# A change to a kernel

A Trainium2 kernel in raw Bass. Each change is traced through the code before it is run; then its result is given, and at the end why.

## The reference

~~~python
import numpy as np
import jax
import jax.numpy as jnp
def _softmax(x, axis=-1):
    return jax.nn.softmax(x, axis=axis)
def _gelu(x):
    return jax.nn.gelu(x, approximate=True)
def _silu(x):
    return jax.nn.silu(x)
def _sigmoid(x):
    return jax.nn.sigmoid(x)
def _layernorm(x, axis=-1, eps=1e-05):
    m = jnp.mean(x, axis=axis, keepdims=True)
    v = jnp.var(x, axis=axis, keepdims=True)
    return (x - m) / jnp.sqrt(v + eps)
def _scatter_add(tgt, idx, src, axis=0):
    return tgt.at[idx].add(src)
def _segment_sum(src, seg, n):
    return jax.ops.segment_sum(src, seg, n)
kernel_name = 'mk_adaln_ffn_d1_seqx_r2_3c370b'
def setup_inputs(seed: int=0):
    np.random.seed(seed)
    _w = jnp.asarray
    def _rec_inputs():
        import jax
        import jax.numpy as jnp
        _rk = jax.random.key(seed)
        x = -0.0003929 + 0.9999 * jax.random.normal(jax.random.fold_in(_rk, 1), (128, 128, 512), jnp.float32)
        _lenS = 128 - jax.random.randint(jax.random.fold_in(_rk, 7), (128,), 0, max(1, 128 // 4) + 1, jnp.int32)
        _lenS2 = 128 - jax.random.randint(jax.random.fold_in(_rk, 8), (128,), 0, max(1, 128 // 4) + 1, jnp.int32)
        itok_B_0_63 = jax.random.randint(jax.random.fold_in(_rk, 11), (128,), 0, 64, jnp.int32)
        return (x, itok_B_0_63)
    x, itok_B_0_63 = _rec_inputs()
    def _L0_cond_setup():
        import jax, jax.numpy as jnp
        import numpy as np
        NUM_CATEGORIES = 64
        INPUT_DIM = 512
        HIDDEN_DIM = 512
        B = 128
        S = 64
        key = jax.random.key(seed)
        kx, kc, kw = jax.random.split(key, 3)
        x = jax.random.normal(kx, (B, S, INPUT_DIM), dtype=jnp.float32)
        cat_ids = jax.random.randint(kc, (B,), 0, NUM_CATEGORIES, dtype=jnp.int32)
        W = 0.02 * jax.random.normal(kw, (NUM_CATEGORIES, INPUT_DIM, HIDDEN_DIM), dtype=jnp.float32)
        b = jnp.zeros((NUM_CATEGORIES, HIDDEN_DIM), dtype=jnp.float32)
        return {'x': x, 'cat_ids': cat_ids, 'W': W, 'b': b}
    _L0_cond_all = _L0_cond_setup()
    _L0_cond_in = {k: v for k, v in _L0_cond_all.items() if k in ('W', 'b')}
    del _L0_cond_all
    def _L0_ffn_setup():
        import jax, jax.numpy as jnp
        import numpy as np
        EPS = 1e-08
        key = jax.random.key(seed)
        kx, kw = jax.random.split(key)
        x = jax.random.normal(kx, (8, 2048, 512), dtype=jnp.float32)
        weight = jax.random.normal(kw, (512, 512), dtype=jnp.float32) * (1.0 / np.sqrt(512))
        return {'x': x, 'weight': weight}
    _L0_ffn_all = _L0_ffn_setup()
    _L0_ffn_in = {k: v for k, v in _L0_ffn_all.items() if k in ('weight',)}
    del _L0_ffn_all
    return {'x': x, 'itok_B_0_63': itok_B_0_63, 'L0_cond_W': _L0_cond_in['W'], 'L0_cond_b': _L0_cond_in['b'], 'L0_ffn_weight': _L0_ffn_in['weight']}
def reference(x, itok_B_0_63, L0_cond_W, L0_cond_b, L0_ffn_weight):
    import jax
    import jax.numpy as jnp
    def _L0_cond_ref(x, cat_ids, W, b):
        import jax, jax.numpy as jnp
        import numpy as np
        NUM_CATEGORIES = 64
        INPUT_DIM = 512
        HIDDEN_DIM = 512
        B = 128
        S = 64
        selected_W = W[cat_ids]
        selected_b = b[cat_ids]
        out = jnp.einsum('bsd,bdh->bsh', x, selected_W) + selected_b[:, None, :]
        return out
    def _L0_ffn_ref(x, weight):
        import jax, jax.numpy as jnp
        import numpy as np
        EPS = 1e-08
        w_scale = jnp.mean(jnp.abs(weight)) + EPS
        u = weight / w_scale
        w_quant = u + jax.lax.stop_gradient(jnp.clip(jnp.round(u), -1.0, 1.0) - u)
        a_scale = jnp.max(jnp.abs(x), axis=-1, keepdims=True) + EPS
        z = jnp.clip(x / a_scale * 127.0, -128.0, 127.0)
        a_quant = z + jax.lax.stop_gradient(jnp.round(z) - z)
        y = jnp.einsum('bsi,oi->bso', a_quant, w_quant)
        y = y * (w_scale * a_scale / 127.0)
        return y
    x = x + _L0_ffn_ref(_L0_cond_ref(x, itok_B_0_63, L0_cond_W, L0_cond_b), L0_ffn_weight)
    return x
_drawn_inputs = setup_inputs
def setup_inputs(seed=0):
    import zlib
    import numpy as np
    out = dict(_drawn_inputs(seed))
    spreads = {'L0_cond_b': (0.0, 0.1)}
    factors = {}
    for name, (base, spread) in spreads.items():
        noise = np.random.default_rng([zlib.crc32(name.encode()), seed]).standard_normal(out[name].shape)
        drawn = base * np.exp(spread * noise) if base else spread * noise
        out[name] = jnp.asarray(drawn.astype(out[name].dtype))
    for name, factor in factors.items():
        out[name] = (out[name] * factor).astype(out[name].dtype)
    return out
~~~

## The kernel

This version passes the check below. Parts that the changes do not touch are left out, as marked.

~~~python
import concourse.bass as bass
from concourse import mybir
from contextlib import ExitStack
F32 = mybir.dt.float32
F32R = mybir.dt.float32r
BF16 = mybir.dt.bfloat16
I32 = mybir.dt.int32
I8 = mybir.dt.int8
ALU = mybir.AluOpType
ACT = mybir.ActivationFunctionType
AX = mybir.AxisListType
P = 128
EPS = 1e-8
LEVELS = 127.0
NEW, W_OFFSET, RAW_OFFSET, CATEGORY, XT_ELEMENT, ROWS_ELEMENT, COLUMNS = 0, 1, 2, 3, 4, 5, 8
SEED_OFFSET, HI_NEW, HI_OFFSET, HI_RAW, HI_OUT, HI_COLUMNS = 0, 1, 2, 3, 4, 8
CAT_COLUMNS = 4
def adaln_ffn(nc, x, x_t, itok, cond_wb, ffn_t, out):
    B, S, D = x.shape
    C, _, W_ROW = cond_wb.shape
    O, KD = D, D // P
    KH = ffn_t.shape[1] // O
    H, W_FREE = KH * P, KD * KH * P
    assert B == P and S == P and W_ROW == W_FREE + H
    U = 8
    W_RING, XT_RING, Q_RING, STAT_RING = 4, 4, 4, 4
    COND_BANKS, PS_RING = 4, 2
    LO_AHEAD, HI_AHEAD, W_AHEAD, XT_AHEAD, ROWS_AHEAD = 3, 4, 6, 5, 1
    X_AHEAD, SEED_AHEAD, T_BEHIND, Y_BEHIND, STORE_BEHIND = 2, 3, 2, 3, 4
    PIECES = 2
    PIECE = W_FREE // PIECES
    BUSY, BUSY_BEHIND = 20, 4
    ctx = ExitStack()
    with ctx:
        def sb(name, shape, dt=F32):
            return ctx.enter_context(nc.sbuf_tensor("sb_" + name, shape, dt))
        def sem(name):
            return ctx.enter_context(nc.semaphore(name))
        w_raw = sb("w_raw", [P, W_RING * W_ROW])
        w_hi = sb("w_hi", [P, W_RING * W_FREE], F32R)
        w_lo = sb("w_lo", [P, W_RING * W_FREE], F32R)
        x_rows = sb("x_rows", [P, U, D])
        xT_raw = sb("xT_raw", [P, XT_RING, D])
        xT_hi = sb("xT_hi", [P, XT_RING, D], F32R)
        xT_lo = sb("xT_lo", [P, XT_RING, D], F32R)
        a_rounded = sb("a_rounded", [P, Q_RING, H], I8)
        aT = sb("aT", [P, Q_RING, H], BF16)
        absmax = sb("absmax", [P, STAT_RING])
        a_step = sb("a_step", [P, STAT_RING])
        a_inv = sb("a_inv", [P, STAT_RING])
        y_scale = sb("y_scale", [P, STAT_RING])
        ident = sb("ident", [P, P])
        ones = sb("ones", [P, P])
        zeros = sb("zeros", [P, H], BF16)
        free_index = sb("free_index", [P, P])
        part_index = sb("part_index", [P, 1])
        cat_row_i = sb("cat_row_i", [P, B], I32)
        cat_col_i = sb("cat_col_i", [P, 1], I32)
        cat_row = sb("cat_row", [P, B])
# ... lines 60 to 77 left out
        cat_col_bf = sb("cat_col_bf", [P, 1], BF16)
        part_index_bf = sb("part_index_bf", [P, 1], BF16)
        n_cats_below = sb("n_cats_below", [P, 1], I32)
        slots = sb("slots", [P, 1], I32)
        w_offset_col = sb("w_offset_col", [P, 1], BF16)
        raw_offset_col = sb("raw_offset_col", [P, 1], BF16)
        table = sb("table", [1, B + W_AHEAD, COLUMNS], I32)
        act_table = sb("act_table", [1, B + HI_AHEAD + STORE_BEHIND, HI_COLUMNS], I32)
        ffn_raw = sb("ffn_raw", [P, KH * O])
        ffn_abs = sb("ffn_abs", [P, KH * O], BF16)
        ffn_sum = sb("ffn_sum", [P, 1])
        w_scale = sb("w_scale", [P, 1])
        w_step = sb("w_step", [P, 1])
        half_up = sb("half_up", [P, 1])
        half_down = sb("half_down", [P, 1])
        ffn_minus = sb("ffn_minus", [P, KH * O], BF16)
        ffnT = sb("ffnT", [P, KH, O], BF16)
        marks = sb("marks", [P, 1])
        def ps(name, dt=F32, n=512):
            return ctx.enter_context(nc.psum_tensor("ps_" + name, [P, n], dt))
        cond_ps = [ps(f"cond{n}") for n in range(COND_BANKS)]
        y_ps = [ps(f"y{n}") for n in range(PS_RING)]
        aT_ps = [ps(f"aT{n}") for n in range(PS_RING)]
        last_halves = (y_ps[(B - 1) % PS_RING], cond_ps[0])
        cat_row_loaded = sem("cat_row_loaded")
        cat_col_loaded = sem("cat_col_loaded")
        ffn_loaded = sem("ffn_loaded")
        w0_loaded = [sem(f"w0_loaded{k}") for k in range(KD)]
        bias0_loaded = sem("bias0_loaded")
        xT_loaded = [sem(f"xT_loaded{n}") for n in range(XT_RING)]
        rows_loaded = [sem(f"rows_loaded{n}") for n in range(U)]
        w_loaded = [sem(f"w_loaded{n}") for n in range(U)]
        w_half_loaded = [sem(f"w_half_loaded{n}") for n in range(U)]
        stored = [sem(f"stored{n}") for n in range(U)]
        consts_done = sem("consts_done")
        start_dve = sem("start_dve")
        first_cat_loaded = sem("first_cat_loaded")
        first_there = sem("first_there")
        next_there = sem("next_there")
        firsts_there = sem("firsts_there")
# ... lines 118 to 143 left out
        cond_mm_done = sem("cond_mm_done")
        absmax_done = sem("absmax_done")
        a_step_done = sem("a_step_done")
        a_inv_done = sem("a_inv_done")
        y_scale_done = sem("y_scale_done")
        a_rounded_done = sem("a_rounded_done")
        aT_done = sem("aT_done")
        aT_moved = sem("aT_moved")
        y_mm_done = sem("y_mm_done")
        y_done = sem("y_done")
        block = ctx.enter_context(nc.Block())
        def row_of(eng, step, first, n):
            _, values = nc.values_load_multi_w_load_instructions(
                table[0:1, bass.ds(step, 1), first:first + n].rearrange("a s c -> a (s c)"),
                engines=[eng.engine], skip_runtime_bounds_check_because=
                "the table's entries are clamped or ranks among 128 when it is computed")
            return values
        def bounded(eng, value, most):
            return nc.s_assert_within(value, 0, most, skip_runtime_bounds_check_because=
                                      "the table's entries are clamped categories, ranks and slots")
        def w_slot(eng, step):
            new, offset = row_of(eng, step, NEW, 2)
            return bounded(eng, new, 1), bounded(eng, offset, (W_RING - 1) * W_FREE)
        def w_raw_slot(eng, step):
            new, offset, raw = row_of(eng, step, NEW, 3)
            return (bounded(eng, new, 1), bounded(eng, offset, (W_RING - 1) * W_FREE),
                    bounded(eng, raw, (W_RING - 1) * W_ROW))
        def over_steps(eng, body):
            for u in range(U):
                body(0, u, True, False)
            with eng.Fori(1, B // U - 1) as group:
                r0 = eng.snap(group * U)
                for u in range(U):
                    body(r0, u, False, False)
            for u in range(U):
                body(B - U, u, False, True)
        def xT_landed(step, n):
            return (step - n) * (16 // XT_RING) + 16
        def rows_landed(step, n):
            return (step - n) * (16 // U) + 16
        def w_landed(step, n):
            return (step - n) * (16 // U) + (0 if n == 0 else 16)
        @block.sync
        def _(sp):
            sp.dma_start(first_cat_i[:, :], itok[0:1].rearrange("(a b) -> a b", a=1)).then_inc(first_cat_loaded, 16)
            sp.dma_start(cat_row_i[:, :], itok.rearrange("(a b) -> a b", a=1).to_broadcast([P, B])).then_inc(cat_row_loaded, 16)
            sp.dma_start(xT_raw[:, 0, :], x_t[0, :, :]).then_inc(xT_loaded[0], 16)
            sp.dma_start(cat_col_i[:, :], itok.rearrange("(p a) -> p a", a=1)).then_inc(cat_col_loaded, 16)
            def load_xT(element, n):
                sp.dma_start(xT_raw[:, n, :],
                             x_t[bass.ds(element, 1), :, :].rearrange("a p f -> (a p) f")).then_inc(xT_loaded[n], 16)
            def load_rows(element, n):
                sp.dma_start(x_rows[:, n, :],
                             x[bass.ds(element, 1), :, :].rearrange("a s d -> (a s) d")).then_inc(rows_loaded[n], 16)
            def load_w(new, _, raw, category, n, freed):
                new = bounded(sp, new, 1)
                raw = bounded(sp, raw, (W_RING - 1) * W_ROW)
                category = bounded(sp, category, C - 1)
                with sp.If(new > 0):
                    if freed is not None:
                        sp.wait_ge(w_lo_done, freed * PIECES)
                        sp.sem_inc(raw_freed, 1)
                        sp.wait_ge(bias_seeded, freed)
                    sp.dma_start(w_raw[:, bass.ds(raw, PIECE)],
                                 cond_wb[bass.ds(category, 1), :, 0:PIECE].rearrange("c p f -> (c p) f"),
                                 ).then_inc(w_half_loaded[n], 16)
                    sp.dma_start(w_raw[:, bass.ds(raw + PIECE, W_ROW - PIECE)],
                                 cond_wb[bass.ds(category, 1), :, PIECE:W_ROW].rearrange("c p f -> (c p) f"),
                                 ).then_inc(w_loaded[n], 16)
                with sp.Else():
                    sp.sem_inc(w_half_loaded[n], 16)
                    sp.sem_inc(w_loaded[n], 16)
# ... lines 216 to 224 left out
                         cond_wb[bass.ds(category, 1), :, W_FREE:W_ROW].rearrange("c p f -> (c p) f")).then_inc(bias0_loaded, 16)
            sp.wait_ge(next_there, 1)
            _, (element,) = nc.values_load_multi_w_load_instructions(
                next_element[0:1, 0:1], engines=[sp.engine], skip_runtime_bounds_check_because="an element among 128")
            load_xT(bounded(sp, element, B - 1), 1)
            sp.dma_start(ffn_raw[:, :], ffn_t[:, :]).then_inc(ffn_loaded, 16)
            sp.dma_start(x_rows[:, 0, :], x[0, :, :]).then_inc(rows_loaded[0], 16)
            def xT_of(row):
                (element,) = row_of(sp, row, XT_ELEMENT, 1)
                return bounded(sp, element, B - 1)
            sp.wait_ge(elements_done, 3)
            for step in range(2, XT_RING):
                load_xT(xT_of(step + W_AHEAD - XT_AHEAD), step)
            sp.wait_ge(table_done, 1)
            for step in range(1, W_RING):
                load_w(*row_of(sp, step, NEW, 4), step, None)
            for step in range(W_RING, W_AHEAD):
# ... lines 242 to 248 left out
                if ahead >= XT_RING:
                    sp.wait_ge(x_lo_done, ahead - XT_RING + 1)
                    load_xT(bounded(sp, row[XT_ELEMENT], B - 1), ahead % XT_RING)
            def body(r0, u, first, last):
                r = r0 + u
                row = row_of(sp, r + W_AHEAD, NEW, ROWS_ELEMENT + 1)
                if not last or u + XT_AHEAD < U:
                    sp.wait_ge(x_lo_done, r + XT_AHEAD - XT_RING + 1)
                    load_xT(bounded(sp, row[XT_ELEMENT], B - 1), (u + XT_AHEAD) % XT_RING)
                if not last or u + ROWS_AHEAD < U:
                    n = (u + ROWS_AHEAD) % U
                    if not first or u + ROWS_AHEAD >= U:
                        sp.wait_ge(stored[n], rows_landed(r + ROWS_AHEAD - U, n))
                    load_rows(bounded(sp, row[ROWS_ELEMENT], B - 1), n)
                if not last or u + W_AHEAD < U:
                    load_w(*row[0:4], (u + W_AHEAD) % U, r + W_AHEAD - W_RING)
            over_steps(sp, body)
            elements = []
            for step in range(B - STORE_BEHIND, B):
                _, (element,) = nc.values_load_multi_w_load_instructions(
                    act_table[0:1, step + HI_AHEAD + STORE_BEHIND:step + HI_AHEAD + STORE_BEHIND + 1,
                              HI_OUT:HI_OUT + 1].rearrange("a s c -> a (s c)"),
                    engines=[sp.engine], skip_runtime_bounds_check_because="an element among 128")
                elements.append(bounded(sp, element, B - 1))
            for step in range(B - STORE_BEHIND, B):
                element = elements[step - B + STORE_BEHIND]
                for half in range(2 if step == B - 1 else 1):
                    first, end = (half * O // 2, (half + 1) * O // 2) if step == B - 1 else (0, O)
                    sp.wait_ge(y_done, step + 1 + half)
                    sp.dma_start(out[bass.ds(element, 1), :, first:end].rearrange("a s o -> (a s) o"),
                                 x_rows[:, step % U, first:end]).then_inc(stored[step % U], 16)
            for n in range(U):
                sp.wait_ge(stored[n], 16 * (B // U) + (16 if n == U - 1 else 0))
        @block.gpsimd
        def _(pool):
            pool.memset(zeros[:, :], 0.0).then_inc(consts_done, 1)
            pool.iota(free_index[:, :], [[1, P]], base=0, channel_multiplier=0,
                      allow_small_or_imprecise_dtypes=True).then_inc(consts_done, 1)
            pool.iota(part_index[:, :], [[1, 1]], base=0, channel_multiplier=1,
                      allow_small_or_imprecise_dtypes=True).then_inc(consts_done, 1)
            pool.memset(ident[:, :], 1.0).then_inc(consts_done, 1)
            pool.wait_ge(consts_done, 4)
            pool.affine_select(out=ident[:, :], in_=ident[:, :], compare_op=ALU.is_equal, fill=0.0,
                               base=0, pattern=[[-1, P]], channel_multiplier=1).then_inc(consts_done, 1)
            pool.memset(table[:, :, :], 0).then_inc(consts_done, 1)
            pool.memset(act_table[:, :, :], 0).then_inc(consts_done, 1)
            pool.memset(ones[:, :], 1.0).then_inc(consts_done, 1)
            def split_x_high(step, n):
                m = n % XT_RING
                pool.wait_ge(xT_loaded[m], xT_landed(step, m))
                pool.sem_inc(x_taken, 1)
                pool.tensor_copy(xT_hi[:, m, :], xT_raw[:, m, :]).then_inc(x_hi_done, 1)
            def split_x_low(step, n):
                m = n % XT_RING
                pool.wait_ge(x_hi_done, step + 1)
                pool.tensor_tensor(xT_lo[:, m, :], xT_raw[:, m, :], xT_hi[:, m, :].bitcast(F32),
                                   ALU.subtract).then_inc(x_lo_done, 1)
            split_x_high(0, 0)
            split_x_low(0, 0)
            for k in range(0, KD, 2):
                pool.wait_ge(w0_hi_done, k + 1)
                pool.tensor_tensor(w_lo[:, k * H:(k + 1) * H], w_raw[:, k * H:(k + 1) * H],
                                   w_hi[:, k * H:(k + 1) * H].bitcast(F32), ALU.subtract).then_inc(w0_lo_pool_done, 1)
# ... lines 312 to 315 left out
            def body(r0, u, first, last):
                r = r0 + u
                pool.wait_ge(cond_mm_done, r + 1)
                if not last or u + X_AHEAD < U:
                    split_x_low(r + X_AHEAD, (u + X_AHEAD) % U)
                s = u % STAT_RING
                if first and u == 0:
                    pool.wait_ge(ffn_scaled, 1)
                pool.wait_ge(absmax_done, r + 1)
                pool.sem_inc(absmax_taken, 1)
                pool.tensor_scalar(y_scale[:, s:s + 1], absmax[:, s:s + 1], EPS, w_step[:, 0:1],
                                   ALU.add, ALU.mult).then_inc(y_scale_done, 1)
                if not last or u + X_AHEAD + 1 < U:
                    split_x_high(r + X_AHEAD + 1, (u + X_AHEAD + 1) % U)
            over_steps(pool, body)
        @block.scalar
        def _(act):
            def act_row(step):
                _, (seeded, new, offset, raw, element) = nc.values_load_multi_w_load_instructions(
                    act_table[0:1, bass.ds(step, 1), 0:HI_OUT + 1].rearrange("a s c -> a (s c)"),
                    engines=[act.engine], skip_runtime_bounds_check_because=
                    "the table's entries are flags, places in rings, and elements among 128, when it is computed")
                return (bounded(act, seeded, (W_RING - 1) * W_ROW), bounded(act, new, 1),
                        bounded(act, offset, (W_RING - 1) * W_FREE), bounded(act, raw, (W_RING - 1) * W_ROW),
                        bounded(act, element, B - 1))
            def seed(raw, n):
                act.activation(cond_ps[n % COND_BANKS][:, :], w_raw[:, bass.ds(raw + W_FREE, H)],
                               ACT.Copy).then_inc(bias_seeded, 1)
            def split_high(new, offset, raw, step, n):
                with act.If(new > 0):
                    for piece in range(PIECES):
                        act.wait_ge((w_half_loaded[n], w_loaded[n])[piece], w_landed(step, n))
                        at = offset + piece * PIECE
                        act.activation(w_hi[:, bass.ds(at, PIECE)], w_raw[:, bass.ds(raw + piece * PIECE, PIECE)],
                                       ACT.Copy).then_inc(w_hi_done, 1)
                with act.Else():
                    if type(step) is not int or step > 1:
                        act.wait_ge(w_hi_done, (step - 1) * PIECES)
                    act.sem_inc(w_hi_done, PIECES)
            act.wait_ge(consts_done, 1)
            act.activation(marks[:, 0:1], zeros[:, 0:1], ACT.Abs)
            def w0_high(k):
                act.wait_ge(w0_loaded[k], 16)
                act.activation(w_hi[:, k * H:(k + 1) * H], w_raw[:, k * H:(k + 1) * H],
                               ACT.Copy).then_inc(w0_hi_done, 1)
            for k in range(KD):
                w0_high(k)
            act.wait_ge(consts_done, 7)
            act.wait_ge(elements_mm_done, 1)
            for column, behind in ((XT_ELEMENT, W_AHEAD - XT_AHEAD), (ROWS_ELEMENT, W_AHEAD - ROWS_AHEAD)):
                act.activation(table[:, behind:behind + B, column], y_ps[1][0:1, 0:B],
                               ACT.Copy).then_inc(elements_done, 1)
            act.activation(act_table[:, HI_AHEAD + STORE_BEHIND:HI_AHEAD + STORE_BEHIND + B, HI_OUT], y_ps[1][0:1, 0:B],
                           ACT.Copy).then_inc(elements_done, 1)
            act.wait_ge(table_done, 1)
            for step in range(1, SEED_AHEAD):
# ... lines 372 to 374 left out
                if step == 1:
                    act.wait_ge(banks_opened, COND_BANKS - 2)
                    act.wait_ge(bias0_loaded, 16)
                seed(seeded, step)
# ... lines 379 to 381 left out
            act.activation(act_table[:, HI_AHEAD - SEED_AHEAD:HI_AHEAD - SEED_AHEAD + B, SEED_OFFSET], table[:, 0:B, RAW_OFFSET],
                           ACT.Copy).then_inc(act_table_done, 1)
            act.activation(act_table[:, 0:B, HI_NEW:HI_RAW + 1], table[:, 0:B, NEW:RAW_OFFSET + 1],
                           ACT.Copy).then_inc(act_table_done, 1)
            act.wait_ge(act_table_done, 2)
            for step in range(1, HI_AHEAD):
                _, new, offset, raw, _ = act_row(step)
                split_high(new, offset, raw, step, step)
            def store(element, step, n):
                act.wait_ge(y_done, step + 1)
                act.dma_start(out[bass.ds(element, 1), :, :].rearrange("a s o -> (a s) o"),
                              x_rows[:, n, :]).then_inc(stored[n], 16)
            def move(step, n, first):
                act.wait_ge(aT_done, step + 1)
                if not first or n >= Q_RING:
                    act.wait_ge(y_mm_done, step - Q_RING + 1)
                packed = aT_ps[n % PS_RING][:, 0:P].bitcast(I8)
                act.activation(aT[:, n % Q_RING, :].rearrange("p (k s) -> p k s", k=KH),
                               packed.rearrange("p (s k) -> p k s", k=KH), ACT.Copy).then_inc(aT_moved, 1)
            def body(r0, u, first, last):
                r = r0 + u
                seeded, new, offset, raw, element = act_row(r + HI_AHEAD)
                if not last or u + SEED_AHEAD < U:
                    n = (u + SEED_AHEAD) % U
                    act.wait_ge(w_loaded[n], w_landed(r + SEED_AHEAD, n))
                    if first and u + SEED_AHEAD == COND_BANKS - 1:
                        act.wait_ge(banks_opened, COND_BANKS - 1)
                    if not first or u + SEED_AHEAD >= COND_BANKS:
                        act.wait_ge(a_rounded_done, r + SEED_AHEAD - COND_BANKS + 1)
                    seed(seeded, n)
                if not first or u >= T_BEHIND:
                    move(r - T_BEHIND, (u - T_BEHIND) % U, first)
                if not first or u >= Q_RING:
                    act.wait_ge(aT_done, r - Q_RING + 1)
                act.wait_ge(a_inv_done, r + 1)
                act.activation(a_rounded[:, u % Q_RING, :], cond_ps[u % COND_BANKS][:, :], ACT.Copy,
                               scale=a_inv[:, u % STAT_RING:u % STAT_RING + 1]).then_inc(a_rounded_done, 1)
                if not first or u >= STORE_BEHIND:
                    store(element, r - STORE_BEHIND, (u - STORE_BEHIND) % U)
                if last and u == U - 1:
                    for n in range(U - T_BEHIND, U):
                        move(B - U + n, n, False)
                if not last or u + HI_AHEAD < U:
                    split_high(new, offset, raw, r + HI_AHEAD, (u + HI_AHEAD) % U)
            over_steps(act, body)
        @block.vector
        def _(dve):
            begun = [0]
            def begin(instruction):
                begun[0] += 1
                instruction.then_inc(start_dve, 1)
            def done():
                dve.wait_ge(start_dve, begun[0])
# ... lines 435 to 437 left out
            begin(dve.tensor_scalar(cat_row[:, :], cat_row_i[:, :], 0.0, float(C - 1), ALU.max, ALU.min))
            dve.wait_ge(consts_done, 5)
            done()
            begin(dve.scalar_tensor_tensor(key_base[:, :], cat_row[:, :], float(B), free_index[:, :], ALU.mult, ALU.add))
# ... lines 442 to 463 left out
            def w0_low(k):
                dve.wait_ge(w0_hi_done, k + 1)
                dve.tensor_tensor(w_lo[:, k * H:(k + 1) * H], w_raw[:, k * H:(k + 1) * H],
                                  w_hi[:, k * H:(k + 1) * H].bitcast(F32), ALU.subtract).then_inc(w0_lo_done, 1)
# ... lines 468 to 477 left out
            dve.wait_ge(table_mm_done, 1)
            dve.wait_ge(consts_done, 6)
            dve.tensor_copy(table[:, 0:B, 0:CAT_COLUMNS],
                            cond_ps[COND_BANKS - 1][0:1, :].rearrange("a (b c) -> a b c", c=CAT_COLUMNS)).then_inc(table_done, 1)
            w0_low(3)
            def split_low(new, offset, raw, step):
                with dve.If(new > 0):
                    for piece in range(PIECES):
                        at = offset + piece * PIECE
                        dve.wait_ge(w_hi_done, (step - 1) * PIECES + piece + 1)
                        dve.tensor_tensor(w_lo[:, bass.ds(at, PIECE)], w_raw[:, bass.ds(raw + piece * PIECE, PIECE)],
                                          w_hi[:, bass.ds(at, PIECE)].bitcast(F32), ALU.subtract).then_inc(w_lo_done, 1)
                with dve.Else():
                    if type(step) is not int or step > 1:
                        dve.wait_ge(w_lo_done, (step - 1) * PIECES)
                    dve.sem_inc(w_lo_done, PIECES)
            dve.wait_ge(table_done, 1)
            split_low(*w_raw_slot(dve, 1), 1)
            def ternary_begin():
                dve.wait_ge(ffn_sum_mm_done, 1)
                begin(dve.tensor_scalar(w_scale[:, :], y_ps[0][:, 8:9], 1.0 / (O * H), EPS, ALU.mult, ALU.add))
                done()
                begin(dve.tensor_scalar(half_up[:, :], w_scale[:, :], 0.5, None, ALU.mult))
                begin(dve.tensor_scalar(half_down[:, :], w_scale[:, :], -0.5, None, ALU.mult))
                dve.tensor_scalar(w_step[:, :], w_scale[:, :], 1.0 / LEVELS, None, ALU.mult).then_inc(ffn_scaled, 1)
                done()
                dve.tensor_scalar(ffn_minus[:, :], ffn_raw[:, :], half_down[:, 0:1], None,
                                  ALU.is_lt).then_inc(ffn_minus_done, 1)
            def ternary_end():
                dve.wait_ge(ffn_minus_done, 1)
                dve.scalar_tensor_tensor(ffnT[:, :, :].rearrange("p k o -> p (k o)"), ffn_raw[:, :], half_up[:, 0:1],
                                         ffn_minus[:, :], ALU.is_gt, ALU.subtract).then_inc(ffn_ternary, 1)
            def result(step, n):
                s = n % STAT_RING
                dve.wait_ge(y_mm_done, step + 1)
                dve.wait_ge(y_scale_done, step + 1)
                dve.wait_ge(rows_loaded[n], rows_landed(step, n))
                dve.scalar_tensor_tensor(x_rows[:, n, :], y_ps[n % PS_RING][:, :], y_scale[:, s:s + 1],
                                         x_rows[:, n, :], ALU.mult, ALU.add).then_inc(y_done, 1)
            def body(r0, u, first, last):
                r = r0 + u
                s = u % STAT_RING
                if not last and not (first and u == 0) or last and u + LO_AHEAD < U:
                    new, offset, raw = w_raw_slot(dve, r + LO_AHEAD)
                dve.wait_ge(cond_mm_done, r + 1)
                if first and u == 0:
                    dve.wait_ge(bias0_loaded, 16)
                    dve.tensor_tensor(cond_ps[0][:, :], cond_ps[0][:, :], w_raw[:, W_FREE:W_ROW], ALU.add).then_inc(bias0_added, 1)
                    dve.wait_ge(bias0_added, 1)
                dve.tensor_reduce(absmax[:, s:s + 1], cond_ps[u % COND_BANKS][:, :], AX.X, ALU.max,
                                  apply_absolute_value=True).then_inc(absmax_done, 1)
                dve.wait_ge(absmax_done, r + 1)
                dve.tensor_scalar(a_step[:, s:s + 1], absmax[:, s:s + 1], EPS, 1.0 / LEVELS,
                                  ALU.add, ALU.mult).then_inc(a_step_done, 1)
                dve.wait_ge(a_step_done, r + 1)
                dve.reciprocal(a_inv[:, s:s + 1], a_step[:, s:s + 1]).then_inc(a_inv_done, 1)
                if first and u == 0:
                    for step in range(2, LO_AHEAD):
                        split_low(*w_raw_slot(dve, step), step)
                    ternary_begin()
                    new, offset, raw = w_raw_slot(dve, LO_AHEAD)
                elif first and u == 1:
                    ternary_end()
                elif not first or u >= Y_BEHIND:
                    result(r - Y_BEHIND, (u - Y_BEHIND) % U)
                if not last or u + LO_AHEAD < U:
                    split_low(new, offset, raw, r + LO_AHEAD)
            over_steps(dve, body)
            for u in range(U - Y_BEHIND, U - 1):
                result(B - U + u, u)
            dve.wait_ge(y_scale_done, B)
            dve.wait_ge(rows_loaded[U - 1], rows_landed(B - 1, U - 1))
            s = (B - 1) % STAT_RING
            for half in range(2):
                dve.wait_ge(y_mm_done, B + half)
                dve.scalar_tensor_tensor(x_rows[:, U - 1, half * O // 2:(half + 1) * O // 2], last_halves[half][:, 0:O // 2],
                                         y_scale[:, s:s + 1], x_rows[:, U - 1, half * O // 2:(half + 1) * O // 2],
                                         ALU.mult, ALU.add).then_inc(y_done, 1)
        @block.tensor
        def _(pe):
            def open_bank(n):
                pe.matmul(cond_ps[n][:, :], zeros[:, 0:P], zeros[:, :], start=True, stop=True,
                          skip_group_check=True).then_inc(banks_opened, 1)
            pe.wait_ge(consts_done, 1)
            for n in range(1, COND_BANKS - 1):
                open_bank(n)
            for _ in range(BUSY):
                pe.matmul(cond_ps[0][:, :], zeros[:, 0:P], zeros[:, :], start=True, stop=True)
            pe.wait_ge(placed, 1)
            pe.matmul(y_ps[1][0:1, 0:B], part_index_bf[:, 0:1], place[:, :], start=True, stop=True).then_inc(elements_mm_done, 1)
            table_ps = cond_ps[COND_BANKS - 1][0:1, :].rearrange("a (b c) -> a b c", c=CAT_COLUMNS)
            pe.wait_ge(firsts_there, 1)
            pe.matmul(y_ps[0][:, 0:1], later_cat[:, :], is_first[:, :], start=True, stop=True).then_inc(counts_mm_done, 1)
            pe.matmul(table_ps[:, :, NEW], is_first[:, 0:1], place[:, :], start=True, stop=False, skip_group_check=True)
            pe.matmul(table_ps[:, :, CATEGORY], cat_col_bf[:, 0:1], place[:, :], start=False, stop=False, skip_group_check=True)
            def rest_of_table():
                pe.wait_ge(offsets_there, 1)
                pe.matmul(table_ps[:, :, W_OFFSET], w_offset_col[:, 0:1], place[:, :], start=False, stop=False, skip_group_check=True)
                pe.matmul(table_ps[:, :, RAW_OFFSET], raw_offset_col[:, 0:1], place[:, :], start=False, stop=True,
                          skip_group_check=True).then_inc(table_mm_done, 1)
            for _ in range(BUSY_BEHIND):
                pe.matmul(cond_ps[0][:, :], zeros[:, 0:P], zeros[:, :], start=True, stop=True)
            rest_of_table()
            def second_product(step, n, first):
                pe.wait_ge(aT_moved, step + 1)
                if first and n == 0:
                    pe.wait_ge(ffn_ternary, 1)
                if not first or n >= PS_RING:
                    pe.wait_ge(y_done, step - PS_RING + 1)
                for k in range(KH):
                    last_mm = pe.matmul(y_ps[n % PS_RING][:, :], aT[:, n % Q_RING, k * P:(k + 1) * P],
                                        ffnT[:, k, :], start=(k == 0), stop=(k == KH - 1))
                last_mm.then_inc(y_mm_done, 1)
            def a_transpose(step, n, first):
                pe.wait_ge(a_rounded_done, step + 1)
                if first and n == 0:
                    pe.wait_ge(consts_done, 5)
                if not first or n >= PS_RING:
                    pe.wait_ge(aT_moved, step - PS_RING + 1)
                pe.transpose(aT_ps[n % PS_RING][:, 0:P], a_rounded[:, n % Q_RING, :].bitcast(F32),
                             ident[:, :]).then_inc(aT_done, 1)
            def body(r0, u, first, last):
                r = r0 + u
                start = first and u == 0
                if start:
                    offset = 0
                else:
                    _, offset = w_slot(pe, r)
                pe.wait_ge(x_lo_done, r + 1)
                if not start:
                    pe.wait_ge(bias_seeded, r)
                n = u % XT_RING
                for k in range(KD):
                    if start:
                        pe.wait_ge((w0_lo_pool_done, w0_lo_done)[k % 2], k // 2 + 1)
                    elif k * PIECES % KD == 0:
                        pe.wait_ge(w_lo_done, (r - 1) * PIECES + k * PIECES // KD + 1)
                    x_hi_k = xT_hi[:, n, k * P:(k + 1) * P]
                    x_lo_k = xT_lo[:, n, k * P:(k + 1) * P]
                    w_hi_k = w_hi[:, bass.ds(offset + k * H, H)]
                    w_lo_k = w_lo[:, bass.ds(offset + k * H, H)]
                    ps_cond = cond_ps[u % COND_BANKS][:, :]
                    pe.matmul(ps_cond, x_hi_k, w_hi_k, start=(start and k == 0), stop=False, skip_group_check=True)
                    pe.matmul(ps_cond, x_hi_k, w_lo_k, start=False, stop=False, skip_group_check=True)
                    last_mm = pe.matmul(ps_cond, x_lo_k, w_hi_k, start=False, stop=(k == KD - 1), skip_group_check=True)
                last_mm.then_inc(cond_mm_done, 1)
                if start:
                    pe.wait_ge(table_done, 1)
                    open_bank(COND_BANKS - 1)
                if first and u == 1:
                    pe.wait_ge(ffn_summed, 1)
                    pe.wait_ge(consts_done, 8)
                    pe.matmul(y_ps[0][:, 8:9], ones[:, :], ffn_sum[:, :], start=True, stop=True).then_inc(ffn_sum_mm_done, 1)
                if not first or u >= T_BEHIND:
                    a_transpose(r - T_BEHIND, (u - T_BEHIND) % U, first)
                if not first or u >= Y_BEHIND:
                    second_product(r - Y_BEHIND, (u - Y_BEHIND) % U, first)
                if last and u == U - 1:
                    a_transpose(r - 1, u - 1, False)
                    second_product(r - 2, u - 2, False)
                    a_transpose(r, u, False)
                    second_product(r - 1, u - 1, False)
                    pe.wait_ge(aT_moved, r + 1)
                    pe.wait_ge(y_done, r - PS_RING + 1)
                    for half in range(2):
                        for k in range(KH):
                            last_mm = pe.matmul(last_halves[half][:, 0:O // 2], aT[:, u % Q_RING, k * P:(k + 1) * P],
                                                ffnT[:, k, half * O // 2:(half + 1) * O // 2], start=(k == 0), stop=(k == KH - 1))
                        last_mm.then_inc(y_mm_done, 1)
            over_steps(pe, body)
def kernel(x, itok_B_0_63, L0_cond_W, L0_cond_b, L0_ffn_weight):
# ... lines 649 to 652 left out
    x, w, ffn = np.asarray(x), np.asarray(L0_cond_W), np.asarray(L0_ffn_weight)
    B, S, D = x.shape
    C, _, H = w.shape
    O = ffn.shape[0]
    x_t = x.reshape(B, S, D // P, P).transpose(0, 3, 2, 1).reshape(B, P, D // P * S)
    w_rows = w.reshape(C, D // P, P, H).transpose(0, 2, 1, 3).reshape(C, P, D // P * H)
    b_rows = np.broadcast_to(np.asarray(L0_cond_b)[:, None, :], (C, P, H))
    wb_rows = np.concatenate([w_rows, b_rows], axis=2)
    ffn_rows = ffn.T.reshape(P, H // P * O)
    arrays, args = {}, []
    given = {"x": x, "x_t": x_t, "itok": itok_B_0_63, "cond_wb": wb_rows, "ffn_t": ffn_rows}
    for name, a in given.items():
        a = np.ascontiguousarray(a)
        arrays[name] = a
        args.append(nc.dram_tensor(name, a.shape, mybir.dt.from_np(a.dtype), kind="ExternalInput").ap())
    out = nc.dram_tensor("out", x.shape, mybir.dt.float32, kind="ExternalOutput").ap()
# ... lines 669 to 671 left out
~~~

## The check

Each version is built for the chip and then run in the instruction-level simulator with its race detector on. The run must end, and the outputs must be finite and agree with the reference within bounds. A version can fail by a data race, a semaphore race, a deadlock, NaN or inf, wrong values, a read of memory that it has not written, or a refusal by the build. The simulator fills memory that was never written with NaN and refuses most reads of bytes that still belong to an earlier tile.

## Change 1, to the kernel above

~~~diff
--- before.py
+++ after.py
@@ -6,6 +6,7 @@
 BF16 = mybir.dt.bfloat16
 I32 = mybir.dt.int32
 I8 = mybir.dt.int8
+I16 = mybir.dt.int16
 ALU = mybir.AluOpType
 ACT = mybir.ActivationFunctionType
 AX = mybir.AxisListType
@@ -24,9 +25,9 @@
     assert B == P and S == P and W_ROW == W_FREE + H
     U = 8
     W_RING, XT_RING, Q_RING, STAT_RING = 4, 4, 4, 4
-    COND_BANKS, PS_RING = 4, 2
-    LO_AHEAD, HI_AHEAD, W_AHEAD, XT_AHEAD, ROWS_AHEAD = 3, 4, 6, 5, 1
-    X_AHEAD, SEED_AHEAD, T_BEHIND, Y_BEHIND, STORE_BEHIND = 2, 3, 2, 3, 4
+    COND_BANKS, PS_RING = 4, 4
+    LO_AHEAD, HI_AHEAD, W_AHEAD, XT_AHEAD = 3, 4, 6, 5
+    X_AHEAD, SEED_AHEAD, T_BEHIND, MOVE_BEHIND, Y_BEHIND, STORE_BEHIND, ROWS_BEHIND = 2, 3, 1, 4, 5, 6, 2
     PIECES = 2
     PIECE = W_FREE // PIECES
     BUSY, BUSY_BEHIND = 20, 4
@@ -44,11 +45,12 @@
         xT_hi = sb("xT_hi", [P, XT_RING, D], F32R)
         xT_lo = sb("xT_lo", [P, XT_RING, D], F32R)
         a_rounded = sb("a_rounded", [P, Q_RING, H], I8)
+        a_pairs = sb("a_pairs", [P, Q_RING, H], I8)
         aT = sb("aT", [P, Q_RING, H], BF16)
         absmax = sb("absmax", [P, STAT_RING])
         a_step = sb("a_step", [P, STAT_RING])
         a_inv = sb("a_inv", [P, STAT_RING])
-        y_scale = sb("y_scale", [P, STAT_RING])
+        y_scale = sb("y_scale", [P, U])
         ident = sb("ident", [P, P])
         ones = sb("ones", [P, P])
         zeros = sb("zeros", [P, H], BF16)
@@ -81,7 +83,7 @@
         slots = sb("slots", [P, 1], I32)
         w_offset_col = sb("w_offset_col", [P, 1], BF16)
         raw_offset_col = sb("raw_offset_col", [P, 1], BF16)
-        table = sb("table", [1, B + W_AHEAD, COLUMNS], I32)
+        table = sb("table", [1, B + W_AHEAD + ROWS_BEHIND, COLUMNS], I32)
         act_table = sb("act_table", [1, B + HI_AHEAD + STORE_BEHIND, HI_COLUMNS], I32)
         ffn_raw = sb("ffn_raw", [P, KH * O])
         ffn_abs = sb("ffn_abs", [P, KH * O], BF16)
@@ -97,7 +99,6 @@
             return ctx.enter_context(nc.psum_tensor("ps_" + name, [P, n], dt))
         cond_ps = [ps(f"cond{n}") for n in range(COND_BANKS)]
         y_ps = [ps(f"y{n}") for n in range(PS_RING)]
-        aT_ps = [ps(f"aT{n}") for n in range(PS_RING)]
         last_halves = (y_ps[(B - 1) % PS_RING], cond_ps[0])
         cat_row_loaded = sem("cat_row_loaded")
         cat_col_loaded = sem("cat_col_loaded")
@@ -108,6 +109,7 @@
         rows_loaded = [sem(f"rows_loaded{n}") for n in range(U)]
         w_loaded = [sem(f"w_loaded{n}") for n in range(U)]
         w_half_loaded = [sem(f"w_half_loaded{n}") for n in range(U)]
+        pairs_landed = [sem(f"pairs_landed{n}") for n in range(Q_RING)]
         stored = [sem(f"stored{n}") for n in range(U)]
         consts_done = sem("consts_done")
         start_dve = sem("start_dve")
@@ -147,7 +149,8 @@
         a_inv_done = sem("a_inv_done")
         y_scale_done = sem("y_scale_done")
         a_rounded_done = sem("a_rounded_done")
-        aT_done = sem("aT_done")
+        rounded_taken = sem("rounded_taken")
+        pairs_freed = sem("pairs_freed")
         aT_moved = sem("aT_moved")
         y_mm_done = sem("y_mm_done")
         y_done = sem("y_done")
@@ -181,6 +184,8 @@
             return (step - n) * (16 // XT_RING) + 16
         def rows_landed(step, n):
             return (step - n) * (16 // U) + 16
+        def pairs_there(step, n):
+            return (step - n) * (16 // Q_RING) + 16
         def w_landed(step, n):
             return (step - n) * (16 // U) + (0 if n == 0 else 16)
         @block.sync
@@ -228,7 +233,12 @@
                 next_element[0:1, 0:1], engines=[sp.engine], skip_runtime_bounds_check_because="an element among 128")
             load_xT(bounded(sp, element, B - 1), 1)
             sp.dma_start(ffn_raw[:, :], ffn_t[:, :]).then_inc(ffn_loaded, 16)
-            sp.dma_start(x_rows[:, 0, :], x[0, :, :]).then_inc(rows_loaded[0], 16)
+            def transpose_pairs(step, n):
+                q = n % Q_RING
+                sp.wait_ge(a_rounded_done, step + 1)
+                sp.sem_inc(rounded_taken, 1)
+                sp.dma_start_transpose(a_pairs[:, q, :].bitcast(I16).rearrange("p (b s) -> p b s", s=S),
+                                       a_rounded[:, q, :].bitcast(I16)).then_inc(pairs_landed[q], 16)
             def xT_of(row):
                 (element,) = row_of(sp, row, XT_ELEMENT, 1)
                 return bounded(sp, element, B - 1)
@@ -252,17 +262,29 @@
             def body(r0, u, first, last):
                 r = r0 + u
                 row = row_of(sp, r + W_AHEAD, NEW, ROWS_ELEMENT + 1)
+                if not first or u >= T_BEHIND:
+                    if not first or u - T_BEHIND >= Q_RING:
+                        sp.wait_ge(aT_moved, r - T_BEHIND - Q_RING + 1)
+                        sp.sem_inc(pairs_freed, 1)
+                    transpose_pairs(r - T_BEHIND, (u - T_BEHIND) % U)
                 if not last or u + XT_AHEAD < U:
                     sp.wait_ge(x_lo_done, r + XT_AHEAD - XT_RING + 1)
                     load_xT(bounded(sp, row[XT_ELEMENT], B - 1), (u + XT_AHEAD) % XT_RING)
-                if not last or u + ROWS_AHEAD < U:
-                    n = (u + ROWS_AHEAD) % U
-                    if not first or u + ROWS_AHEAD >= U:
-                        sp.wait_ge(stored[n], rows_landed(r + ROWS_AHEAD - U, n))
+                if not first or u >= ROWS_BEHIND:
+                    n = (u - ROWS_BEHIND) % U
+                    if not first:
+                        sp.wait_ge(stored[n], rows_landed(r - ROWS_BEHIND - U, n))
                     load_rows(bounded(sp, row[ROWS_ELEMENT], B - 1), n)
                 if not last or u + W_AHEAD < U:
                     load_w(*row[0:4], (u + W_AHEAD) % U, r + W_AHEAD - W_RING)
             over_steps(sp, body)
+            for step in range(B - ROWS_BEHIND, B):
+                (element,) = row_of(sp, step + W_AHEAD + ROWS_BEHIND, ROWS_ELEMENT, 1)
+                sp.wait_ge(stored[step % U], rows_landed(step - U, step % U))
+                load_rows(bounded(sp, element, B - 1), step % U)
+            for step in range(B - T_BEHIND, B):
+                sp.wait_ge(aT_moved, step - Q_RING + 1)
+                transpose_pairs(step, step % U)
             elements = []
             for step in range(B - STORE_BEHIND, B):
                 _, (element,) = nc.values_load_multi_w_load_instructions(
@@ -323,7 +345,7 @@
                     pool.wait_ge(ffn_scaled, 1)
                 pool.wait_ge(absmax_done, r + 1)
                 pool.sem_inc(absmax_taken, 1)
-                pool.tensor_scalar(y_scale[:, s:s + 1], absmax[:, s:s + 1], EPS, w_step[:, 0:1],
+                pool.tensor_scalar(y_scale[:, u:u + 1], absmax[:, s:s + 1], EPS, w_step[:, 0:1],
                                    ALU.add, ALU.mult).then_inc(y_scale_done, 1)
                 if not last or u + X_AHEAD + 1 < U:
                     split_x_high(r + X_AHEAD + 1, (u + X_AHEAD + 1) % U)
@@ -362,7 +384,7 @@
                 w0_high(k)
             act.wait_ge(consts_done, 7)
             act.wait_ge(elements_mm_done, 1)
-            for column, behind in ((XT_ELEMENT, W_AHEAD - XT_AHEAD), (ROWS_ELEMENT, W_AHEAD - ROWS_AHEAD)):
+            for column, behind in ((XT_ELEMENT, W_AHEAD - XT_AHEAD), (ROWS_ELEMENT, W_AHEAD + ROWS_BEHIND)):
                 act.activation(table[:, behind:behind + B, column], y_ps[1][0:1, 0:B],
                                ACT.Copy).then_inc(elements_done, 1)
             act.activation(act_table[:, HI_AHEAD + STORE_BEHIND:HI_AHEAD + STORE_BEHIND + B, HI_OUT], y_ps[1][0:1, 0:B],
@@ -392,12 +414,12 @@
                 act.dma_start(out[bass.ds(element, 1), :, :].rearrange("a s o -> (a s) o"),
                               x_rows[:, n, :]).then_inc(stored[n], 16)
             def move(step, n, first):
-                act.wait_ge(aT_done, step + 1)
+                act.wait_ge(pairs_landed[n % Q_RING], pairs_there(step, n % Q_RING))
                 if not first or n >= Q_RING:
                     act.wait_ge(y_mm_done, step - Q_RING + 1)
-                packed = aT_ps[n % PS_RING][:, 0:P].bitcast(I8)
-                act.activation(aT[:, n % Q_RING, :].rearrange("p (k s) -> p k s", k=KH),
-                               packed.rearrange("p (s k) -> p k s", k=KH), ACT.Copy).then_inc(aT_moved, 1)
+                act.activation(aT[:, n % Q_RING, :].rearrange("p (b t s) -> p b t s", t=2, s=S),
+                               a_pairs[:, n % Q_RING, :].rearrange("p (b s t) -> p b t s", t=2, s=S),
+                               ACT.Copy).then_inc(aT_moved, 1)
             def body(r0, u, first, last):
                 r = r0 + u
                 seeded, new, offset, raw, element = act_row(r + HI_AHEAD)
@@ -409,17 +431,15 @@
                     if not first or u + SEED_AHEAD >= COND_BANKS:
                         act.wait_ge(a_rounded_done, r + SEED_AHEAD - COND_BANKS + 1)
                     seed(seeded, n)
-                if not first or u >= T_BEHIND:
-                    move(r - T_BEHIND, (u - T_BEHIND) % U, first)
-                if not first or u >= Q_RING:
-                    act.wait_ge(aT_done, r - Q_RING + 1)
+                if not first or u >= MOVE_BEHIND:
+                    move(r - MOVE_BEHIND, (u - MOVE_BEHIND) % U, first)
                 act.wait_ge(a_inv_done, r + 1)
                 act.activation(a_rounded[:, u % Q_RING, :], cond_ps[u % COND_BANKS][:, :], ACT.Copy,
                                scale=a_inv[:, u % STAT_RING:u % STAT_RING + 1]).then_inc(a_rounded_done, 1)
                 if not first or u >= STORE_BEHIND:
                     store(element, r - STORE_BEHIND, (u - STORE_BEHIND) % U)
                 if last and u == U - 1:
-                    for n in range(U - T_BEHIND, U):
+                    for n in range(U - MOVE_BEHIND, U):
                         move(B - U + n, n, False)
                 if not last or u + HI_AHEAD < U:
                     split_high(new, offset, raw, r + HI_AHEAD, (u + HI_AHEAD) % U)
@@ -508,11 +528,10 @@
                 dve.scalar_tensor_tensor(ffnT[:, :, :].rearrange("p k o -> p (k o)"), ffn_raw[:, :], half_up[:, 0:1],
                                          ffn_minus[:, :], ALU.is_gt, ALU.subtract).then_inc(ffn_ternary, 1)
             def result(step, n):
-                s = n % STAT_RING
                 dve.wait_ge(y_mm_done, step + 1)
                 dve.wait_ge(y_scale_done, step + 1)
                 dve.wait_ge(rows_loaded[n], rows_landed(step, n))
-                dve.scalar_tensor_tensor(x_rows[:, n, :], y_ps[n % PS_RING][:, :], y_scale[:, s:s + 1],
+                dve.scalar_tensor_tensor(x_rows[:, n, :], y_ps[n % PS_RING][:, :], y_scale[:, n:n + 1],
                                          x_rows[:, n, :], ALU.mult, ALU.add).then_inc(y_done, 1)
             def body(r0, u, first, last):
                 r = r0 + u
@@ -547,7 +566,7 @@
                 result(B - U + u, u)
             dve.wait_ge(y_scale_done, B)
             dve.wait_ge(rows_loaded[U - 1], rows_landed(B - 1, U - 1))
-            s = (B - 1) % STAT_RING
+            s = U - 1
             for half in range(2):
                 dve.wait_ge(y_mm_done, B + half)
                 dve.scalar_tensor_tensor(x_rows[:, U - 1, half * O // 2:(half + 1) * O // 2], last_halves[half][:, 0:O // 2],
@@ -588,14 +607,6 @@
                     last_mm = pe.matmul(y_ps[n % PS_RING][:, :], aT[:, n % Q_RING, k * P:(k + 1) * P],
                                         ffnT[:, k, :], start=(k == 0), stop=(k == KH - 1))
                 last_mm.then_inc(y_mm_done, 1)
-            def a_transpose(step, n, first):
-                pe.wait_ge(a_rounded_done, step + 1)
-                if first and n == 0:
-                    pe.wait_ge(consts_done, 5)
-                if not first or n >= PS_RING:
-                    pe.wait_ge(aT_moved, step - PS_RING + 1)
-                pe.transpose(aT_ps[n % PS_RING][:, 0:P], a_rounded[:, n % Q_RING, :].bitcast(F32),
-                             ident[:, :]).then_inc(aT_done, 1)
             def body(r0, u, first, last):
                 r = r0 + u
                 start = first and u == 0
@@ -628,15 +639,11 @@
                     pe.wait_ge(ffn_summed, 1)
                     pe.wait_ge(consts_done, 8)
                     pe.matmul(y_ps[0][:, 8:9], ones[:, :], ffn_sum[:, :], start=True, stop=True).then_inc(ffn_sum_mm_done, 1)
-                if not first or u >= T_BEHIND:
-                    a_transpose(r - T_BEHIND, (u - T_BEHIND) % U, first)
                 if not first or u >= Y_BEHIND:
                     second_product(r - Y_BEHIND, (u - Y_BEHIND) % U, first)
                 if last and u == U - 1:
-                    a_transpose(r - 1, u - 1, False)
-                    second_product(r - 2, u - 2, False)
-                    a_transpose(r, u, False)
-                    second_product(r - 1, u - 1, False)
+                    for behind in range(Y_BEHIND - 1, 0, -1):
+                        second_product(r - behind, u - behind, False)
                     pe.wait_ge(aT_moved, r + 1)
                     pe.wait_ge(y_done, r - PS_RING + 1)
                     for half in range(2):
@@ -658,7 +665,7 @@
     w_rows = w.reshape(C, D // P, P, H).transpose(0, 2, 1, 3).reshape(C, P, D // P * H)
     b_rows = np.broadcast_to(np.asarray(L0_cond_b)[:, None, :], (C, P, H))
     wb_rows = np.concatenate([w_rows, b_rows], axis=2)
-    ffn_rows = ffn.T.reshape(P, H // P * O)
+    ffn_rows = ffn.T.reshape(H // (2 * P), P, 2, O).transpose(1, 0, 2, 3).reshape(P, H // P * O)
     arrays, args = {}, []
     given = {"x": x, "x_t": x_t, "itok": itok_B_0_63, "cond_wb": wb_rows, "ffn_t": ffn_rows}
     for name, a in given.items():
~~~

### Trace

1. Hunks in order.
- `I16` is added.
- Constants: `PS_RING` 4, `T_BEHIND` 1, `MOVE_BEHIND` 4, `Y_BEHIND` 5, `STORE_BEHIND` 6, `ROWS_BEHIND` 2; `ROWS_AHEAD` goes.
- New `a_pairs` [128, 4, 512] int8; `y_scale` gets 8 columns.
- `table` gets 136 rows; `act_table` 138.
- `aT_ps` goes; PSUM holds 4 `cond_ps` and 4 `y_ps`.
- Semaphores: `pairs_landed[0..3]`, `rounded_taken`, `pairs_freed` come; `aT_done` goes.
- `pairs_there` is added.
- SP: the early load of `x_rows[:, 0]` goes; `transpose_pairs` is added; the body transposes step r-1 and loads rows of step r-2; two tail loops follow.
- Pool writes `y_scale[:, u]`.
- ACT: `ROWS_ELEMENT` column shifts by 8; `move` reads `a_pairs`; the wait on `aT_done` before the `a_rounded` write goes.
- DVE reads `y_scale[:, n]`.
- PE: `a_transpose` goes; the tail runs four `second_product`.
- Host: new layout of `ffn_rows`.

2. Space and legality. PSUM: 4 + 4 banks of 512 fp32 fill the 8 banks. SBUF grows by 2048 bytes for `a_pairs`, 16 for `y_scale`, 64 for each table; the total cannot be formed, because declarations are left out. The Trainium skill, "DMA: Bandwidth & Descriptors", asks of a DMA transpose an HWDGE queue, an SBUF destination, a 2-byte dtype (it names bf16 and fp16), partitions in multiples of 16 and 32-byte alignment. SP issues it, the source is [128, 256] int16, slots are 512 bytes apart. Whether the builder takes int16 or a 3-D destination, the Trainium skill does not say; this stays a risk. All transposes come from SP, one stream.

3. Layout. Block b of the transpose gives `a_pairs[p, b, s]` = pair 128b+p of row s, so byte t is h = 256b+2p+t. `move` writes `aT` as (b t s), so k = 2b+t. The host gives `ffn_rows[p, b, t, o]` = `ffn.T[256b+2p+t, o]`. The contraction indices agree.

4. Is `a_rounded` overwritten while its transpose reads it? The wait `aT_done >= r-3` is gone. For r=4, ACT runs `move(0)` first, which waits `pairs_landed[0] >= 16`: the transpose of step 0 is complete before slot 0 is rewritten. For r=12: `pairs_there(8, 0)` = 48, the third transpose in slot 0. `MOVE_BEHIND` = `Q_RING` closes it.

5. `a_pairs` reuse. SP in body r=5 waits `aT_moved >= 1` before transposing step 4 into slot 0; `move(0)` comes in ACT body 4, which does not need that transpose. The tail, step 127, waits `aT_moved >= 124`, met by `move(123)` in ACT body 127. This wait also puts each increment of `pairs_landed[q]` after the earlier wait on it, so one DMA per semaphore is in flight.

6. Row table in the body. ACT writes element j to row j+8. SP body r reads row r+6, which holds element r-2, the step `load_rows` wants. Body 2 loads step 0 and replaces the removed prologue load. Body 127 reads row 133, element 125. `rows_landed(0, 0)` = 16 still counts the first load. The wait on `stored[n]`: r=8, n=6 gives `rows_landed(-2, 6)` = 0, right, since slot 6 is fresh; r=10, n=0 gives 16, the store of step 0 in ACT body 6.

7. Row table in the tail. For step 126 the row is 126+6+2 = 134, holding element 126; for 127 row 135, the last of 136. The waits are `rows_landed(118, 6)` = 240, the 15th store in slot 6, from ACT body 124, and 240 in slot 7, from ACT body 125. Neither store needs a tail load or the last transpose. DVE waits `rows_landed(126, 6)` = 256, the 16th load. Counts match.

8. Does SP's tail order lock? ACT body 127 needs `move(123)`, then writes `a_rounded` 127, stores step 121 after `y_done >= 122`, then moves 124 to 127. `result(121)` is in DVE body 126, after `second_product(121)` in PE body 126. SP transposes 127 after `a_rounded_done >= 128`, then stores 122 to 127. PE's tail: step 123 needs `aT_moved >= 124`, `y_done >= 120`; step 126 needs `y_done >= 123`; the halves need `y_done >= 124`, `result(123)` in DVE's tail. `move(127)` waits `y_mm_done >= 124`, from step 123. Every wait has an earlier producer. Final `stored` counts stay 256, and 272 for slot 7.

9. Cycles in the steady state. ACT body r: seed(r+3), move(r-4), round r after `a_inv` r, store(r-6), `split_high(r+4)`, which needs the weights of r+4, loaded in SP body r-2. That body needs `a_rounded_done >= r-2`, `aT_moved >= r-6`, `x_lo_done >= r`, a store of r-12, `w_lo_done >= 2r` and `bias_seeded >= r`: all earlier. PE body r needs x low of r, from Pool body r-2, loaded in SP body r-5, and w low of r, from DVE body r-3. DVE body r needs `second_product(r-5)` in PE body r, which needs `move(r-5)` from ACT body r-1, and rows of r-5 from SP body r-3. No edge returns to its own step.

10. `y_scale` ring of 8. Pool writes column u of step r after `absmax_done >= r+1`, over step r-8, read by `result(r-8)` in DVE body r-3. Is that read complete? PE body r-1 waits `y_done >= (r-6)-4+1` = r-9, too little; body r waits after its cond matmuls. Through ACT: `cond_mm` r waits w low of r, whose increment comes in DVE body r-3 after `result(r-8)` on the same FIFO queue; `absmax` r is later still on DVE. The read is ordered by DVE's in-order queue, as it was before with ring 4, lag 3, and now with more slack. PE's wait on x low and ACT's store waits add further paths.

11. `y_ps` with 4 banks. `second_product(step)` waits `y_done >= step-3`, the read of step-4 in the same bank. First uses: `y_ps[0]` follows `ffn_ternary`, after the read of column 8; `y_ps[1]` follows `aT_moved >= 2`, after ACT's table copies; banks 2 and 3 open with `start=True`. The use of column 0 of `y_ps[0]` is in left-out lines. `last_halves[0]` is bank 3, freed by `y_done >= 124`. `last_halves[1]` is `cond_ps[0]`, last read by rounding of step 124, before `aT_moved >= 128`.

12. `aT` reuse: `move(step)` waits `y_mm_done >= step-3`; with n = u-4 in the first group n < 4 skips it on fresh slots. The removed `consts_done >= 5` guarded `ident` only for the transpose. `HI_OUT` element j sits in row j+10; ACT body r reads row r+4, element r-6; SP's tail reads up to row 137. SP's prologue lines 242 to 248 are left out, so a use of `ROWS_AHEAD` there cannot be seen.

13. No printed line gives a fault. The riskiest new access is the rewrite of `a_rounded` against the transposing DMA, closed by the `pairs_landed` wait in `move(r - MOVE_BEHIND)`. The open risk is the build's treatment of the int16 SBUF-to-SBUF transpose with a blocked destination. The version is expected to pass.

Verdict before the run: it passes the check (chance of passing: 66 in 100).

### Result

The version passed the check. It also gave the right result on a Trainium2 chip.

## Why change 1 passed

A near version produced NaN or inf:

~~~text
NonfiniteError: sb_a_rounded has 183 nan elements, 0.5584716796875%
~~~

From that version to this one:

~~~diff
--- before.py
+++ after.py
@@ -7,4 +7,5 @@
 I32 = mybir.dt.int32
 I8 = mybir.dt.int8
+I16 = mybir.dt.int16
 ALU = mybir.AluOpType
 ACT = mybir.ActivationFunctionType
@@ -237,6 +238,6 @@
                 sp.wait_ge(a_rounded_done, step + 1)
                 sp.sem_inc(rounded_taken, 1)
-                sp.dma_start_transpose(a_pairs[:, q, :].bitcast(BF16).rearrange("p (b s) -> p b s", s=S),
-                                       a_rounded[:, q, :].bitcast(BF16)).then_inc(pairs_landed[q], 16)
+                sp.dma_start_transpose(a_pairs[:, q, :].bitcast(I16).rearrange("p (b s) -> p b s", s=S),
+                                       a_rounded[:, q, :].bitcast(I16)).then_inc(pairs_landed[q], 16)
             def xT_of(row):
                 (element,) = row_of(sp, row, XT_ELEMENT, 1)
~~~

The exposed operand is the source of `sp.dma_start_transpose`. `a_rounded` holds int8 values, and the Trainium skill, "DMA: Bandwidth & Descriptors", limits the transpose to 2-byte dtypes, so the change moves two neighbours as one element. The type of that view decides the case.

The near version used `a_rounded[:, q, :].bitcast(BF16)`. Two int8 bytes read as bf16 form a NaN when the high byte is 127 or -1 and the low byte is negative but not -128. The message names `sb_a_rounded`, and 183 is 0.558% of 32768 = 128 × 256, one slot counted in 2-byte elements. That fits this view. Unwritten memory is unlikely, since the wait `a_rounded_done >= step + 1` precedes the read and only a small fraction is NaN.

The message and the diff show that the bf16 view of this DMA's source was checked for NaN. `bitcast(I16)` has no NaN pattern, and `move` reads the bytes back as int8. The kernel before the change read `a_rounded[:, n % Q_RING, :].bitcast(F32)` in a PE transpose and passed the check; what protected that PE transpose is not shown.

The skill page lists only bf16 and fp16, yet int16 built and was right on the chip. Whether the bf16 view harms data on the chip: not run.

The trace in hindsight. Step 4 closed the real ordering risk. Step 2 left int16 and the 3-D destination open; the build and the chip run settle both. It did not see that the integer view is what avoids the NaN check. Step 10's "ordered by DVE's in-order queue" holds: Pool waits `absmax_done >= r+1`, and the `tensor_reduce` that raises it stands on DVE's queue after `result(r-8)`; the kernel before the change passed on the same kind of order. Its label "Through ACT" is wrong, since that path runs on DVE, and its last sentence is unsupported: x low is Pool's own work, and although `store(r-8)` waits `y_done >= r-7` in ACT body r-2, the `seed(r+2)` that follows, PE's `bias_seeded` wait and `cond_mm_done` reach Pool only two steps later. Step 9's "from ACT body r-1" and its counts hold. Steps 2, 11 and 12 rested on left-out lines.

To carry over. When packed int8 data is bitcast to a 2-byte type for a DMA transpose, check whether the byte pairs can form NaN in that view; an int16 view passed here where a bf16 view tripped the NaN check.
